# Fetch the first sixteen rows of each batch once, through a look-ahead buffer that serves both the group statistics and the first residual pair; re-split the statistics slots and batch loops to match

A Trainium2 kernel in raw Bass, reviewed for correctness before it was run.

## The reference

~~~python
import numpy as np
import jax
import jax.numpy as jnp
def _softmax(x, axis=-1):
    return jax.nn.softmax(x, axis=axis)
def _gelu(x):
    return jax.nn.gelu(x, approximate=True)
def _silu(x):
    return jax.nn.silu(x)
def _sigmoid(x):
    return jax.nn.sigmoid(x)
def _layernorm(x, axis=-1, eps=1e-5):
    m = jnp.mean(x, axis=axis, keepdims=True)
    v = jnp.var(x, axis=axis, keepdims=True)
    return (x - m) / jnp.sqrt(v + eps)
def _scatter_add(tgt, idx, src, axis=0):
    return tgt.at[idx].add(src)
def _segment_sum(src, seg, n):
    return jax.ops.segment_sum(src, seg, n)
kernel_name = 'mk_conv_preact_d1_conv_nhwc256_6165e3'
def setup_inputs(seed: int = 0):
    np.random.seed(seed)
    _w = jnp.asarray
    def _rec_inputs():
        import jax
        import jax.numpy as jnp
        _gk = jax.random.key(seed)
        x = 1.508e-05 + 1 * jax.random.normal(jax.random.fold_in(_gk, 1), (4, 256, 256, 256), jnp.float32)
        return x
    x = _rec_inputs()
    def _L0_conv_setup():
        import jax, jax.numpy as jnp
        import numpy as np
        DB4 = np.array([0.23037781330885523, 0.7148465705525415, 0.6308807679295904, -0.02798376941698385, -0.18703481171888114, 0.030841381835986965, 0.032883011666982945, -0.010597401784997278], dtype=np.float32)
        def _corr_valid(u, f):
            L = f.shape[0]
            B = int(np.prod(u.shape[:-1]))
            out = jax.lax.conv_general_dilated(u.reshape(B, 1, u.shape[-1]), f.reshape(1, 1, L), window_strides=(1,), padding='VALID', dimension_numbers=('NCW', 'OIW', 'NCW'))
            return out.reshape(u.shape[:-1] + (out.shape[-1],))
        def _recon_axis(s, w, h0, h1, axis):
            L = h0.shape[0]
            P = (L - 2) // 2 + 1
            x = jnp.stack([s, w])
            x = jnp.moveaxis(x, axis + 1, -1)
            N = x.shape[-1]
            x = jnp.concatenate([x[..., N - P:], x], axis=-1)[..., 1:]
            up = jnp.stack([jnp.zeros_like(x), x], axis=-1).reshape(x.shape[:-1] + (-1,))
            up = jnp.pad(up, [(0, 0)] * (up.ndim - 1) + [(0, 1)])
            y = _corr_valid(up[0], h0) + _corr_valid(up[1], h1)
            return jnp.moveaxis(y, -1, axis)
        key = jax.random.key(seed)
        x = jax.random.normal(key, (4, 256, 256, 256), dtype=jnp.float32)
        h = jnp.asarray(DB4)
        return {'x': x, 'h': h}
    _L0_conv_all = _L0_conv_setup()
    _L0_conv_in = {k: v for k, v in _L0_conv_all.items() if k in ('h', )}
    del _L0_conv_all
    return {
        "x": x,
        "L0_conv_h": _L0_conv_in["h"],
    }
def reference(x, L0_conv_h):
    import jax
    import jax.numpy as jnp
    def _L0_conv_ref(x, h):
        import jax, jax.numpy as jnp
        import numpy as np
        DB4 = np.array([0.23037781330885523, 0.7148465705525415, 0.6308807679295904, -0.02798376941698385, -0.18703481171888114, 0.030841381835986965, 0.032883011666982945, -0.010597401784997278], dtype=np.float32)
        def _corr_valid(u, f):
            L = f.shape[0]
            B = int(np.prod(u.shape[:-1]))
            out = jax.lax.conv_general_dilated(u.reshape(B, 1, u.shape[-1]), f.reshape(1, 1, L), window_strides=(1,), padding='VALID', dimension_numbers=('NCW', 'OIW', 'NCW'))
            return out.reshape(u.shape[:-1] + (out.shape[-1],))
        def _recon_axis(s, w, h0, h1, axis):
            L = h0.shape[0]
            P = (L - 2) // 2 + 1
            x = jnp.stack([s, w])
            x = jnp.moveaxis(x, axis + 1, -1)
            N = x.shape[-1]
            x = jnp.concatenate([x[..., N - P:], x], axis=-1)[..., 1:]
            up = jnp.stack([jnp.zeros_like(x), x], axis=-1).reshape(x.shape[:-1] + (-1,))
            up = jnp.pad(up, [(0, 0)] * (up.ndim - 1) + [(0, 1)])
            y = _corr_valid(up[0], h0) + _corr_valid(up[1], h1)
            return jnp.moveaxis(y, -1, axis)
        h0 = h[::-1]
        sign = jnp.where(jnp.arange(h.shape[0]) % 2 == 0, -1.0, 1.0).astype(h.dtype)
        h1 = sign * h
        out = x
        for axis in range(1, x.ndim):
            s, w = jnp.split(out, 2, axis=axis)
            out = _recon_axis(s, w, h0, h1, axis)
        return out
    def _gn(v, G=32, eps=1e-5):
        B_, H_, W_, C_ = v.shape
        g = v.reshape(B_, H_, W_, G, C_ // G)
        m = jnp.mean(g, axis=(1, 2, 4), keepdims=True)
        s = jnp.var(g, axis=(1, 2, 4), keepdims=True)
        return ((g - m) / jnp.sqrt(s + eps)).reshape(v.shape)
    def _ln_c(v, eps=1e-6):
        m = jnp.mean(v, axis=-1, keepdims=True)
        s = jnp.var(v, axis=-1, keepdims=True)
        return (v - m) / jnp.sqrt(s + eps)
    def _ln_t(v, eps=1e-5):
        m = jnp.mean(v, axis=-1, keepdims=True)
        s = jnp.var(v, axis=-1, keepdims=True)
        return (v - m) / jnp.sqrt(s + eps)
    def _to_tokens(v):
        B_, H_, W_, C_ = v.shape
        return v.reshape(B_, H_ * W_, C_)
    def _from_tokens(t, like):
        return t.reshape(like.shape)
    x = x + _L0_conv_ref(_gn(x), L0_conv_h)
    return x
_drawn_inputs = setup_inputs
def setup_inputs(seed=0):
    import zlib
    import numpy as np
    out = dict(_drawn_inputs(seed))
    spreads = {}
    factors = {}
    for name, (base, spread) in spreads.items():
        noise = np.random.default_rng([zlib.crc32(name.encode()), seed]).standard_normal(out[name].shape)
        drawn = base * np.exp(spread * noise) if base else spread * noise
        out[name] = jnp.asarray(drawn.astype(out[name].dtype))
    for name, factor in factors.items():
        out[name] = (out[name] * factor).astype(out[name].dtype)
    return out
~~~

## The kernel before

This version passed the check below.

~~~python
from contextlib import ExitStack
import numpy as np
import concourse.bass as bass
from concourse import mybir
P = 128
B, H, W, C = 4, 256, 256, 256
PAIRS = 128
TAPS = 8
GROUPS = 32
GC = C // GROUPS
EPS = 1e-5
CP = 4
CHUNKS = PAIRS // CP
ROWS = 2 * CP
WP = 4
TILES = PAIRS // WP
UNITS = 4
TPU = TILES // UNITS
UW = W // UNITS
HALO = TAPS - 2
N1 = (2 * WP + HALO) * ROWS
NC2 = P + HALO
RING = 8
QS = 4
POS = 32
PIECES = 4
ST_TILES = H * W // (P * POS)
UPB = CHUNKS * UNITS
FREE = 1
SLOTS = 2
SHARE = [0, 5, 5, 5, 5, 4, 4, 4]
assert 2 * ST_TILES == CHUNKS and 2 * UNITS == RING and sum(SHARE) == GROUPS
O_H, O_W = 0, 2 * ROWS
O_C = O_W + 2 * WP + HALO
O_S = O_C + NC2
NCOEF = O_S + 2
F32 = mybir.dt.float32
ALU = mybir.AluOpType
ACT = mybir.ActivationFunctionType
AX = mybir.AxisListType
def tap_table():
    t = np.zeros((P, TAPS, NCOEF), np.float32)
    def put(p, col, high, d):
        if 0 <= d < TAPS:
            if high:
                t[p, TAPS - 1 - d, col] = 1.0 if d % 2 == 0 else -1.0
            else:
                t[p, d, col] = 1.0
    for p in range(P):
        strip, rest = p % 2, p // 2
        hh, hi, wh, wi = rest // 32, rest // 8 % 4, rest // 4 % 2, rest % 4
        for phase in range(2):
            for n in range(ROWS):
                put(p, O_H + phase * ROWS + n, hh, n - 2 * hi + (0 if strip == phase else ROWS))
        for n in range(2 * WP + HALO):
            put(p, O_W + n, wh, n - 2 * wi)
        for n in range(NC2):
            put(p, O_C + n, p // 64, n - 2 * (p % 64))
    for i in range(TAPS):
        t[:, i, O_S] = 1.0
        t[:, i, O_S + 1] = 1.0 if i % 2 else -1.0
    return t
def group_masks():
    m = np.zeros((P, 2, GROUPS), np.float32)
    for ct in range(2):
        for p in range(P):
            c = (0 if p < 64 else 128) + 64 * ct + p % 64
            m[p, ct, c // GC] = 1.0
    return m
def wavelet_preact_kernel(nc, x, h, taps, gmask, out):
    x_rows = x.rearrange("b h w c -> (b h) (w c)")
    out_rows = out.rearrange("b h w c -> (b h) (w c)")
    x_strip = x.rearrange("b h (v t i) c -> i (b h v) t c", v=2, i=WP)
    x_strip_t = x.rearrange("b h (v t i) c -> t (b h v) i c", v=2, i=WP)
    x_stats = x.rearrange("b h w c -> (b h w c)").rearrange("(n p f) -> n p f", p=P, f=POS * C)
    with ExitStack() as ctx:
        def sb(name, shape):
            return ctx.enter_context(nc.sbuf_tensor(name, shape, F32))
        def sem(name):
            return ctx.enter_context(nc.semaphore(name))
        strip = sb("strip", [P, TILES, C])
        stats_in = [sb(f"stats_in{s}", [P, POS * C]) for s in range(2)]
        resid = [sb(f"resid{s}", [P, QS * C]) for s in range(RING)]
        y1 = [[sb(f"y1_{s}{ct}", [P, UW * ROWS]) for ct in range(2)] for s in range(2)]
        records = sb("records", [P, ST_TILES, GROUPS, 6])
        dev = sb("dev", [P, ST_TILES, GROUPS, 2])
        dev2 = sb("dev2", [P, ST_TILES, GROUPS, 2])
        taps_sb = sb("taps_sb", [P, TAPS, NCOEF])
        mask_sb = sb("mask_sb", [P, 2, GROUPS])
        h_sb = sb("h_sb", [P, TAPS])
        coef = [sb(f"coef{s}", [P, NCOEF]) for s in range(2)]
        m_hw = sb("m_hw", [P, 2, N1])
        ones = sb("ones", [P, P])
        part = sb("part", [P, GROUPS])
        gstat = sb("gstat", [P, 2, GROUPS])
        var_sb = sb("var_sb", [P, GROUPS])
        std_sb = sb("std_sb", [P, GROUPS])
        junk = sb("junk", [P, GROUPS])
        chan = sb("chan", [P, 2, 2])
        neg_mr = sb("neg_mr", [P, 2])
        row_sums = sb("row_sums", [P, 2, P])
        mean_lhs = sb("mean_lhs", [P, 2, 2, P])
        m_cr = sb("m_cr", [P, 2, NC2])
        means_w3 = sb("means_w3", [P, 2 * C])
        ps1 = [[ctx.enter_context(nc.psum_tensor(f"ps1_{s}{ct}", [P, 512], F32)) for ct in range(2)] for s in range(2)]
        ps2 = [ctx.enter_context(nc.psum_tensor(f"ps2_{s}", [P, 2, 512], F32)) for s in range(2)]
        consts_loaded = sem("consts_loaded")
        coef_ready = sem("coef_ready")
        dve_chain = sem("dve_chain")
        head_loaded = [sem(f"head_loaded{s}") for s in range(2)]
        last_loaded = [sem(f"last_loaded{s}") for s in range(2)]
        tail_loaded = [sem(f"tail_loaded{s}") for s in range(2)]
        head_used = sem("head_used")
        last_used = sem("last_used")
        stats_loaded = [sem(f"stats_loaded{s}") for s in range(2)]
        stats_used = [sem(f"stats_used{s}") for s in range(2)]
        resid_loaded = [sem(f"resid_loaded{s}") for s in range(RING)]
        stored = [sem(f"stored{s}") for s in range(RING)]
        hw_done = sem("hw_done")
        y1_ready = sem("y1_ready")
        c_done = sem("c_done")
        centred = sem("centred")
        wrapped = sem("wrapped")
        summed = sem("summed")
        part_ready = sem("part_ready")
        part_summed = sem("part_summed")
        var_ready = sem("var_ready")
        std_ready = sem("std_ready")
        mean_lhs_ready = sem("mean_lhs_ready")
        means_done = sem("means_done")
        norm_ready = sem("norm_ready")
        m_c = coef[1][:, O_C:O_C + NC2]
        HEAD = range(0, 2 * TPU)
        TAIL = range(2 * TPU, TILES - 1)
        LAST = TILES - 1
        block = ctx.enter_context(nc.Block())
        @block.sync
        def _(sp):
            sp.dma_start(taps_sb[:, :, :], taps).then_inc(consts_loaded, 16)
            sp.dma_start(mask_sb[:, :, :], gmask).then_inc(consts_loaded, 16)
            sp.dma_start(h_sb[:, :], h.partition_broadcast(P)).then_inc(consts_loaded, 16)
            for free in [hw_done, head_used, last_used] + stats_used:
                sp.sem_inc(free, FREE)
            def load_stats(tile, s, piece, uses):
                if piece == 0:
                    sp.wait_ge(stats_used[s], uses)
                n = POS * C // PIECES
                sp.dma_start(stats_in[s][:, piece * n:(piece + 1) * n],
                             x_stats[bass.ds(tile, 1), :, piece * n:(piece + 1) * n].rearrange("o p f -> (o p) f")
                             ).then_inc(stats_loaded[s], 16)
            with sp.Fori(0, ST_TILES // 2) as i:
                for s in range(2):
                    for piece in range(PIECES):
                        load_stats(i * 2 + s, s, piece, i + FREE)
            for piece in range(2):
                load_stats(ST_TILES, 0, piece, ST_TILES // 2 + FREE)
            def load_tiles(row, half, tiles, done):
                for hh in range(2):
                    for wi in range(WP):
                        p0 = hh * 64 + wi * 2 + half
                        sp.dma_start(strip[p0:p0 + 57:8, tiles.start:tiles.stop, :],
                                     x_strip[wi, bass.ds((row + hh * PAIRS) * 2, ROWS), tiles.start:tiles.stop, :]
                                     ).then_inc(done[half], 16)
            def load_last(row, half):
                for hh in range(2):
                    p0 = hh * 64 + half
                    sp.dma_start(strip[p0:p0 + 63:2, LAST, :],
                                 x_strip_t[LAST, bass.ds((row + hh * PAIRS) * 2, ROWS), :, :]
                                 ).then_inc(last_loaded[half], 16)
            def four_chunks(b, i, stats_now, stats_next, start=False):
                before = b * H + (PAIRS - CP)
                for c in range(4):
                    pair, j = divmod(c, 2)
                    row = b * H + i * (4 * CP) + c * CP
                    def load_resid(u):
                        s = j * UNITS + u
                        if not (start and pair == 0 and isinstance(b, int) and b == 0):
                            sp.wait_ge(stored[s], b * (8 * CHUNKS) + i * 32 + pair * 16)
                        src = x_rows[bass.ds(b * H + i * (4 * ROWS) + c * ROWS, ROWS), u * UW * C:(u + 1) * UW * C]
                        sp.dma_start(resid[s][:, :], src.rearrange("h (w f) -> w h f", w=16)
                                     ).then_inc(resid_loaded[s], 16)
                    def load_piece(half):
                        if j == 0 and stats_now:
                            load_stats(b * ST_TILES + i * 2 + (ST_TILES + pair), pair, 2 + half, None)
                        if j == 1 and stats_next[pair]:
                            load_stats(b * ST_TILES + i * 2 + (ST_TILES + pair + 1), 1 - pair, half,
                                       b * (ST_TILES // 2) + i + (ST_TILES // 2 + pair + FREE))
                    for u in range(2):
                        load_resid(u)
                    sp.wait_ge(head_used, b * CHUNKS + i * 4 + (c + FREE))
                    if start and c == 0:
                        load_tiles(before, 1, HEAD, head_loaded)
                    load_tiles(row, j, HEAD, head_loaded)
                    load_piece(0)
                    load_resid(2)
                    sp.wait_ge(last_used, b * CHUNKS + i * 4 + (c + FREE))
                    if start and c == 0:
                        load_last(before, 1)
                    load_last(row, j)
                    load_resid(3)
                    sp.wait_ge(hw_done, b * (2 * UPB) + i * (8 * UNITS) + (c * 2 * UNITS + FREE))
                    if start and c == 0:
                        load_tiles(before, 1, TAIL, tail_loaded)
                    load_tiles(row, j, TAIL, tail_loaded)
                    load_piece(1)
            four_chunks(0, 0, True, (True, True), start=True)
            with sp.Fori(1, CHUNKS // 4) as i:
                four_chunks(0, i, True, (True, True))
            with sp.Fori(1, B - 2) as b:
                four_chunks(b, 0, True, (True, True), start=True)
                with sp.Fori(1, CHUNKS // 4) as i:
                    four_chunks(b, i, True, (True, True))
            four_chunks(B - 2, 0, True, (True, True), start=True)
            with sp.Fori(1, CHUNKS // 4 - 1) as i:
                four_chunks(B - 2, i, True, (True, True))
            four_chunks(B - 2, CHUNKS // 4 - 1, True, (True, False))
            four_chunks(B - 1, 0, False, (False, False), start=True)
            with sp.Fori(1, CHUNKS // 4) as i:
                four_chunks(B - 1, i, False, (False, False))
        @block.gpsimd
        def _(pool):
            def centre(s, b, kk):
                pool.wait_ge(resid_loaded[s], b * (8 * CHUNKS) + kk * 16 + 16)
                r4 = resid[s][:, :].rearrange("p (n f) -> p n f", n=2)
                m4 = means_w3[:, :].rearrange("p (n f) -> p n f", n=1).broadcast_to([P, 2, 2 * C])
                nc.gpsimd.tensor_tensor(r4, r4, m4, ALU.add).then_inc(centred, 1)
            def store(s, b, kk):
                j, u = divmod(s, UNITS)
                pool.wait_ge(summed, b * (2 * UPB) + kk * (2 * RING) + (2 * s + 2 + SLOTS))
                dst = out_rows[bass.ds(b * H + kk * (2 * ROWS) + j * ROWS, ROWS), u * UW * C:(u + 1) * UW * C]
                pool.dma_start(dst.rearrange("h (w f) -> w h f", w=16), resid[s][:, :]).then_inc(stored[s], 16)
            with pool.Fori(0, B) as b:
                pool.wait_ge(norm_ready, b + 1)
                for s in range(UNITS):
                    centre(s, b, 0)
                with pool.Fori(0, CHUNKS // 2 - 1) as kk:
                    for s in range(RING):
                        if s < UNITS:
                            centre(s + UNITS, b, kk)
                        else:
                            centre(s - UNITS, b, kk + 1)
                        store(s, b, kk)
                for s in range(RING):
                    if s < UNITS:
                        centre(s + UNITS, b, CHUNKS // 2 - 1)
                    store(s, b, CHUNKS // 2 - 1)
            for s in range(RING):
                pool.wait_ge(stored[s], 16 * B * CHUNKS // 2)
        @block.tensor
        def _(pe):
            pe.wait_ge(coef_ready, 1)
            def rows_width(j, b, kk):
                phase, u = divmod(j, UNITS)
                first = u * TPU
                full = [(t, 0, N1, (t - first) * 2 * WP * ROWS) for t in range(first, first + TPU - 1)]
                edge = (first + TPU - 1, 0, 2 * WP * ROWS, (TPU - 1) * 2 * WP * ROWS)
                halo = ((first - 1) % TILES, 2 * WP * ROWS, N1, 0)
                def product(ct, what, start, stop):
                    t, a, z, at = what
                    return nc.tensor.matmul(ps1[j % 2][ct][:, at:at + z - a], strip[:, t, ct * P:(ct + 1) * P],
                                            m_hw[:, phase, a:z], start=start, stop=stop, skip_group_check=True)
                even = b * (CHUNKS // 2) + kk + 1
                odd = b * (CHUNKS // 2 + 1) + kk + (1 if phase == 0 else 2)
                def strips_in(loaded, per_strip):
                    if phase == 0:
                        pe.wait_ge(loaded[0], even * per_strip)
                    pe.wait_ge(loaded[1], odd * per_strip)
                if u == 0:
                    strips_in(head_loaded, 16 * 2 * WP)
                elif u == 2:
                    strips_in(tail_loaded, 16 * 2 * WP)
                if u == 0:
                    for ct in range(2):
                        for n, what in enumerate(full + [edge]):
                            product(ct, what, n == 0, False)
                    strips_in(last_loaded, 32)
                    for ct in range(2):
                        product(ct, halo, False, True).then_inc(hw_done, 1)
                    return
                lead, rest = (halo, full + [edge]) if u < 3 else (edge, [halo] + full)
                for ct in range(2):
                    mm = product(ct, lead, True, False)
                if u == 2:
                    mm.then_inc(head_used, 1)
                if u == 3:
                    mm.then_inc(last_used, 1)
                for ct in range(2):
                    for n, what in enumerate(rest):
                        mm = product(ct, what, False, n == len(rest) - 1)
                    mm.then_inc(hw_done, 1)
            def channel_product(o, data, m):
                nc.tensor.matmul(o[:, 0:NC2], data[0], m[0], start=True, stop=False, skip_group_check=True)
                return nc.tensor.matmul(o[:, P:P + NC2], data[1], m[1], start=False, stop=True, skip_group_check=True)
            def channels(j, b, kk):
                if j == 0:
                    pe.wait_ge(norm_ready, b + 1)
                pe.wait_ge(y1_ready, b * (2 * UPB) + kk * (2 * RING) + (2 * j + 2))
                for half in range(SLOTS):
                    pe.wait_ge(summed, b * (2 * UPB) + kk * (2 * RING) + (2 * j + half + 1))
                    for n in range(2):
                        q = 2 * half + n
                        mm = channel_product(ps2[half][:, n, :],
                                             [y1[j % 2][ct][:, q * P:(q + 1) * P] for ct in range(2)],
                                             [m_cr[:, ct, :] for ct in range(2)])
                    mm.then_inc(c_done, 1)
            with pe.Fori(0, B) as b:
                rows_width(0, b, 0)
                pe.wait_ge(summed, b * (2 * UPB) + SLOTS)
                for n in range(2):
                    pe.wait_ge(part_ready, b * 2 + (n + 1))
                    nc.tensor.matmul(ps2[0][:, 0, n * GROUPS:(n + 1) * GROUPS], ones[:, :], part[:, :], start=True, stop=True
                                     ).then_inc(part_summed, 1)
                pe.wait_ge(mean_lhs_ready, b + 1)
                for a in range(2):
                    mm = channel_product(ps2[1][:, a, :], [mean_lhs[:, ct, a, :] for ct in range(2)], [m_c, m_c])
                mm.then_inc(means_done, 1)
                with pe.Fori(0, CHUNKS // 2 - 1) as kk:
                    for j in range(RING):
                        if j < RING - 1:
                            rows_width(j + 1, b, kk)
                        else:
                            rows_width(0, b, kk + 1)
                        channels(j, b, kk)
                for j in range(RING):
                    if j < RING - 1:
                        rows_width(j + 1, b, CHUNKS // 2 - 1)
                    channels(j, b, CHUNKS // 2 - 1)
        @block.scalar
        def _(act):
            with act.Fori(0, B) as b:
                act.wait_ge(var_ready, b + 1)
                nc.scalar.activation(std_sb[:, :], var_sb[:, :], ACT.Sqrt).then_inc(std_ready, 1)
                with act.Fori(0, CHUNKS // 2) as kk:
                    for j in range(RING):
                        for ct in range(2):
                            act.wait_ge(hw_done, b * (2 * UPB) + kk * (2 * RING) + (2 * j + ct + 1 + FREE))
                            for z in range(2):
                                src = ps1[j % 2][ct][64 * z:64 * z + 64, :]
                                dst = y1[j % 2][z][64 * ct:64 * ct + 64, :]
                                last = nc.scalar.activation(dst.rearrange("p (q w h) -> p q w h", q=QS, h=ROWS),
                                                            src.rearrange("p (w q h) -> p q w h", q=QS, h=ROWS),
                                                            ACT.Copy)
                            last.then_inc(y1_ready, 1)
        @block.vector
        def _(dve):
            count = [0]
            def link(ins):
                count[0] += 1
                ins.then_inc(dve_chain, 1)
                dve.wait_ge(dve_chain, count[0])
            dve.wait_ge(consts_loaded, 48)
            link(nc.vector.memset(ones[:, :], 1.0 / (2 * ST_TILES * P)))
            link(nc.vector.tensor_scalar(coef[0][:, :], taps_sb[:, 0, :], h_sb[:, 0:1], None, ALU.mult))
            for i in range(1, TAPS):
                link(nc.vector.scalar_tensor_tensor(out=coef[i % 2][:, :], in0=taps_sb[:, i, :], scalar=h_sb[:, i:i + 1],
                                                    in1=coef[(i + 1) % 2][:, :], op0=ALU.mult, op1=ALU.add))
            NW = 2 * WP + HALO
            for phase in range(2):
                a_w = coef[1][:, O_W:O_W + NW].rearrange("p (w o) -> p w o", o=1).broadcast_to([P, NW, ROWS])
                a_h = coef[1][:, O_H + phase * ROWS:O_H + (phase + 1) * ROWS].rearrange("p (o h) -> p o h", o=1
                                                                                        ).broadcast_to([P, NW, ROWS])
                link(nc.vector.tensor_tensor(m_hw[:, phase, :].rearrange("p (w h) -> p w h", h=ROWS), a_w, a_h, ALU.mult))
            for a in range(2):
                for e in range(2):
                    link(nc.vector.tensor_scalar(row_sums[:, a, e:P:2], ones[:, 0:P // 2], float(2 * ST_TILES * P),
                                                 coef[1][:, O_S + e:O_S + e + 1], ALU.mult, ALU.mult))
                link(nc.vector.tensor_scalar(row_sums[:, a, :], row_sums[:, a, :], coef[1][:, O_S + a:O_S + a + 1],
                                             None, ALU.mult))
            SETUP = count[0]
            nc.vector.memset(junk[:, :], 0.0).then_inc(coef_ready, 1)
            nc.vector.memset(dev[:, 0, 0, :], 0.0).then_inc(summed, SLOTS)
            def group_stats(s, k, g0, g1, loads, last):
                if g0 == 0:
                    dve.wait_ge(stats_loaded[s], loads)
                view = stats_in[s][:, :].rearrange("p (s c) -> p s c", c=C)
                for g in range(g0, g1):
                    ins = nc.vector.bn_stats(records[:, bass.ds(k, 1), g, :].rearrange("p o f -> p (o f)"),
                                             view[:, :, g * GC:(g + 1) * GC])
                if last:
                    ins.then_inc(stats_used[s], 1)
            def finish_stats(b):
                n = [0]
                CHAIN = 18
                def link(ins):
                    n[0] += 1
                    ins.then_inc(dve_chain, 1)
                    dve.wait_ge(dve_chain, b * CHAIN + (SETUP + n[0]))
                for s in range(2):
                    dve.wait_ge(stats_used[s], b * (ST_TILES // 2) + (ST_TILES // 2 + FREE))
                rec = records[:, :, :, :].rearrange("p k g (s r) -> p r k g s", r=3)
                means, sq = rec[:, 1], rec[:, 2]
                nc.vector.tensor_reduce(part[:, :], means.rearrange("p k g s -> p g k s"), AX.XY, ALU.add
                                        ).then_inc(part_ready, 1)
                dve.wait_ge(part_summed, b * 2 + 1)
                link(nc.vector.tensor_copy(gstat[:, 0, :], ps2[0][:, 0, 0:GROUPS]))
                mean_b = gstat[:, 0:1, :].rearrange("p o (g e) -> p o g e", e=1).broadcast_to([P, ST_TILES, GROUPS, 2])
                link(nc.vector.tensor_tensor(dev[:, :, :, :], means, mean_b, ALU.subtract))
                d1, d2 = (v[:, :, :, :].rearrange("p k g s -> p (k g s)") for v in (dev, dev2))
                link(nc.vector.scalar_tensor_tensor(out=d2, in0=d1, scalar=float(POS * GC // 2), in1=d1,
                                                    op0=ALU.mult, op1=ALU.mult))
                link(nc.vector.tensor_tensor(dev[:, :, :, :], dev2[:, :, :, :], sq, ALU.add))
                nc.vector.tensor_reduce(part[:, :], dev[:, :, :, :].rearrange("p k g s -> p g k s"), AX.XY, ALU.add
                                        ).then_inc(part_ready, 1)
                dve.wait_ge(part_summed, b * 2 + 2)
                nc.vector.tensor_scalar(var_sb[:, :], ps2[0][:, 0, GROUPS:2 * GROUPS], 2.0 / (POS * GC), EPS,
                                        ALU.mult, ALU.add).then_inc(var_ready, 1)
                dve.wait_ge(std_ready, b + 1)
                r0, vr, r = std_sb[:, :], junk[:, :], gstat[:, 1, :]
                link(nc.vector.reciprocal(r0, std_sb[:, :]))
                link(nc.vector.tensor_tensor(vr, var_sb[:, :], r0, ALU.mult))
                link(nc.vector.tensor_tensor(vr, vr, r0, ALU.mult))
                link(nc.vector.tensor_scalar(vr, vr, -0.5, 1.5, ALU.mult, ALU.add))
                link(nc.vector.tensor_tensor(r, r0, vr, ALU.mult))
                for ct in range(2):
                    for v in range(2):
                        link(nc.vector.tensor_tensor_reduce(junk[:, :], gstat[:, v, :], mask_sb[:, ct, :], 1.0, 0.0,
                                                            ALU.mult, ALU.add, chan[:, ct, v:v + 1]))
                    link(nc.vector.scalar_tensor_tensor(out=neg_mr[:, ct:ct + 1], in0=chan[:, ct, 0:1], scalar=-1.0,
                                                        in1=chan[:, ct, 1:2], op0=ALU.mult, op1=ALU.mult))
                    for a in range(2):
                        ins = nc.vector.tensor_scalar(mean_lhs[:, ct, a, :], row_sums[:, a, :], neg_mr[:, ct:ct + 1],
                                                      None, ALU.mult)
                    link(nc.vector.tensor_scalar(m_cr[:, ct, :], m_c, chan[:, ct, 1:2], None, ALU.mult))
                nc.vector.memset(junk[:, 1:2], 0.0).then_inc(mean_lhs_ready, 1)
                dve.wait_ge(means_done, b + 1)
                w3 = means_w3[:, :].rearrange("p (a c) -> p a c", c=C)
                link(nc.vector.tensor_copy(w3, ps2[1][:, :, 0:C]))
                nc.vector.tensor_tensor(w3[:, :, 0:HALO], ps2[1][:, :, C:C + HALO], w3[:, :, 0:HALO], ALU.add
                                        ).then_inc(norm_ready, 1)
                assert n[0] == CHAIN
            with dve.Fori(0, ST_TILES // 2) as i:
                for s in range(2):
                    group_stats(s, i * 2 + s, 0, GROUPS, i * (16 * PIECES) + 16 * PIECES, True)
            def batch(b, ahead):
                finish_stats(b)
                with dve.Fori(0, CHUNKS // 4) as i:
                    for unit in range(2 * RING):
                        pair, s = divmod(unit, RING)
                        dve.wait_ge(centred, b * UPB + i * (2 * RING) + (unit + 1))
                        for half in range(SLOTS):
                            r = resid[s][:, half * 2 * C:(half + 1) * 2 * C].rearrange("p (q c) -> p q c", c=C)
                            count_halves = b * (2 * UPB) + i * (4 * RING) + (2 * unit + half + 1)
                            dve.wait_ge(c_done, count_halves)
                            nc.vector.tensor_tensor(r[:, :, 0:HALO], ps2[half][:, :, C:C + HALO], r[:, :, 0:HALO], ALU.add
                                                    ).then_inc(wrapped, 1)
                            dve.wait_ge(wrapped, count_halves)
                            nc.vector.tensor_tensor(r, ps2[half][:, :, 0:C], r, ALU.add).then_inc(summed, 1)
                        if ahead and SHARE[s]:
                            g0 = sum(SHARE[:s])
                            group_stats(pair, i * 2 + pair, g0, g0 + SHARE[s],
                                        b * (8 * PIECES * ST_TILES) + i * (16 * PIECES)
                                        + 16 * PIECES * (ST_TILES // 2 + 1), s == RING - 1)
            with dve.Fori(0, B - 1) as b:
                batch(b, True)
            batch(B - 1, False)
def kernel(**inputs):
    import numpy as _np
    import concourse.bacc as _bacc
    from concourse import mybir as _mybir
    from concourse.bass_utils import run_bass_kernel_spmd as _run
    nc = _bacc.Bacc("TRN2", target_bir_lowering=False, num_devices=1)
    arrays, args = {}, []
    host = {"x": inputs["x"], "L0_conv_h": inputs["L0_conv_h"], "taps": tap_table(), "gmask": group_masks()}
    for name, a in host.items():
        a = _np.ascontiguousarray(a)
        arrays[f"in_{name}_dram"] = a
        args.append(nc.dram_tensor(f"in_{name}_dram", a.shape, _mybir.dt.from_np(a.dtype), kind="ExternalInput").ap())
    args.append(nc.dram_tensor("out_0_dram", (B, H, W, C), _mybir.dt.from_np(_np.dtype("float32")),
                               kind="ExternalOutput").ap())
    wavelet_preact_kernel(nc, *args)
    r = _run(nc, [arrays], core_ids=[0])
    return r.results[0]["out_0_dram"]
~~~

## The change

The first statistics tile of a batch and the residual rows of its first chunk pair are the same sixteen image rows, so they are now fetched once into `resid_ahead` instead of twice. The Vector engine takes that tile's `bn_stats` from this buffer as the sixteenth record. GpSimd then centres the first pair out of it into the `resid` ring, so at a batch start the loading queue no longer waits for the previous batch's last stores. The other fifteen tiles go through the two `stats_in` slots, eight and seven uses per batch (`USES`), and the SP, GpSimd and Vector loops are peeled at batch start and end accordingly.

~~~diff
--- before.py
+++ after.py
@@ -28,9 +28,10 @@
 UPB = CHUNKS * UNITS
 FREE = 1
 SLOTS = 2
 SHARE = [0, 5, 5, 5, 5, 4, 4, 4]
-assert 2 * ST_TILES == CHUNKS and 2 * UNITS == RING and sum(SHARE) == GROUPS
+USES = [ST_TILES // 2, ST_TILES // 2 - 1]
+assert ROWS * W * 2 == P * POS and 2 * ST_TILES == CHUNKS and 2 * UNITS == RING and sum(SHARE) == GROUPS
 O_H, O_W = 0, 2 * ROWS
 O_C = O_W + 2 * WP + HALO
 O_S = O_C + NC2
 NCOEF = O_S + 2
@@ -79,8 +80,9 @@
         def sem(name):
             return ctx.enter_context(nc.semaphore(name))
         strip = sb("strip", [P, TILES, C])
         stats_in = [sb(f"stats_in{s}", [P, POS * C]) for s in range(2)]
+        resid_ahead = sb("resid_ahead", [P, RING * QS * C])
         resid = [sb(f"resid{s}", [P, QS * C]) for s in range(RING)]
         y1 = [[sb(f"y1_{s}{ct}", [P, UW * ROWS]) for ct in range(2)] for s in range(2)]
         records = sb("records", [P, ST_TILES, GROUPS, 6])
         dev = sb("dev", [P, ST_TILES, GROUPS, 2])
@@ -114,8 +116,10 @@
         last_used = sem("last_used")
         stats_loaded = [sem(f"stats_loaded{s}") for s in range(2)]
         stats_used = [sem(f"stats_used{s}") for s in range(2)]
         resid_loaded = [sem(f"resid_loaded{s}") for s in range(RING)]
+        ahead_loaded = sem("ahead_loaded")
+        ahead_counted = sem("ahead_counted")
         stored = [sem(f"stored{s}") for s in range(RING)]
         hw_done = sem("hw_done")
         y1_ready = sem("y1_ready")
         c_done = sem("c_done")
@@ -147,14 +151,25 @@
                 n = POS * C // PIECES
                 sp.dma_start(stats_in[s][:, piece * n:(piece + 1) * n],
                              x_stats[bass.ds(tile, 1), :, piece * n:(piece + 1) * n].rearrange("o p f -> (o p) f")
                              ).then_inc(stats_loaded[s], 16)
-            with sp.Fori(0, ST_TILES // 2) as i:
+            def load_ahead(b, quarter):
+                for s in range(2 * quarter, 2 * quarter + 2):
+                    j, u = divmod(s, UNITS)
+                    n = QS * C
+                    sp.dma_start(resid_ahead[:, s * n:(s + 1) * n],
+                                 x_rows[bass.ds(b * H + j * ROWS, ROWS), u * UW * C:(u + 1) * UW * C]
+                                 .rearrange("h (w f) -> w h f", w=16)).then_inc(ahead_loaded, 16)
+            with sp.Fori(0, USES[1]) as i:
                 for s in range(2):
                     for piece in range(PIECES):
-                        load_stats(i * 2 + s, s, piece, i + FREE)
+                        load_stats(i * 2 + (s + 1), s, piece, i + FREE)
+            for piece in range(PIECES):
+                load_stats(ST_TILES - 1, 0, piece, USES[1] + FREE)
+            for quarter in range(4):
+                load_ahead(0, quarter)
             for piece in range(2):
-                load_stats(ST_TILES, 0, piece, ST_TILES // 2 + FREE)
+                load_stats(ST_TILES + 1, 0, piece, USES[0] + FREE)
             def load_tiles(row, half, tiles, done):
                 for hh in range(2):
                     for wi in range(WP):
                         p0 = hh * 64 + wi * 2 + half
@@ -166,26 +181,35 @@
                     p0 = hh * 64 + half
                     sp.dma_start(strip[p0:p0 + 63:2, LAST, :],
                                  x_strip_t[LAST, bass.ds((row + hh * PAIRS) * 2, ROWS), :, :]
                                  ).then_inc(last_loaded[half], 16)
-            def four_chunks(b, i, stats_now, stats_next, start=False):
+            def four_chunks(b, i, start=False, end=False):
                 before = b * H + (PAIRS - CP)
                 for c in range(4):
                     pair, j = divmod(c, 2)
                     row = b * H + i * (4 * CP) + c * CP
                     def load_resid(u):
+                        if start and pair == 0:
+                            return
                         s = j * UNITS + u
-                        if not (start and pair == 0 and isinstance(b, int) and b == 0):
-                            sp.wait_ge(stored[s], b * (8 * CHUNKS) + i * 32 + pair * 16)
+                        sp.wait_ge(stored[s], b * (8 * CHUNKS) + i * 32 + pair * 16)
                         src = x_rows[bass.ds(b * H + i * (4 * ROWS) + c * ROWS, ROWS), u * UW * C:(u + 1) * UW * C]
                         sp.dma_start(resid[s][:, :], src.rearrange("h (w f) -> w h f", w=16)
                                      ).then_inc(resid_loaded[s], 16)
                     def load_piece(half):
-                        if j == 0 and stats_now:
-                            load_stats(b * ST_TILES + i * 2 + (ST_TILES + pair), pair, 2 + half, None)
-                        if j == 1 and stats_next[pair]:
-                            load_stats(b * ST_TILES + i * 2 + (ST_TILES + pair + 1), 1 - pair, half,
-                                       b * (ST_TILES // 2) + i + (ST_TILES // 2 + pair + FREE))
+                        last = isinstance(b, int) and b == B - 1
+                        following = not (isinstance(b, int) and b == B - 2)
+                        if last:
+                            return
+                        if end and c in (1, 2):
+                            if c == 1 and half == 0:
+                                sp.wait_ge(centred, b * UPB + RING)
+                            load_ahead(b + 1, 2 * (c - 1) + half)
+                        elif j == 0:
+                            load_stats(b * ST_TILES + i * 2 + (ST_TILES + pair + 1), pair, 2 + half, None)
+                        elif not end or following:
+                            uses = b * USES[1 - pair] + i + (USES[1 - pair] + pair + FREE)
+                            load_stats(b * ST_TILES + i * 2 + (ST_TILES + pair + 2), 1 - pair, half, uses)
                     for u in range(2):
                         load_resid(u)
                     sp.wait_ge(head_used, b * CHUNKS + i * 4 + (c + FREE))
                     if start and c == 0:
@@ -202,49 +226,55 @@
                     if start and c == 0:
                         load_tiles(before, 1, TAIL, tail_loaded)
                     load_tiles(row, j, TAIL, tail_loaded)
                     load_piece(1)
-            four_chunks(0, 0, True, (True, True), start=True)
-            with sp.Fori(1, CHUNKS // 4) as i:
-                four_chunks(0, i, True, (True, True))
-            with sp.Fori(1, B - 2) as b:
-                four_chunks(b, 0, True, (True, True), start=True)
-                with sp.Fori(1, CHUNKS // 4) as i:
-                    four_chunks(b, i, True, (True, True))
-            four_chunks(B - 2, 0, True, (True, True), start=True)
-            with sp.Fori(1, CHUNKS // 4 - 1) as i:
-                four_chunks(B - 2, i, True, (True, True))
-            four_chunks(B - 2, CHUNKS // 4 - 1, True, (True, False))
-            four_chunks(B - 1, 0, False, (False, False), start=True)
-            with sp.Fori(1, CHUNKS // 4) as i:
-                four_chunks(B - 1, i, False, (False, False))
+            def batch(b):
+                four_chunks(b, 0, start=True)
+                with sp.Fori(1, CHUNKS // 4 - 1) as i:
+                    four_chunks(b, i)
+                four_chunks(b, CHUNKS // 4 - 1, end=True)
+            with sp.Fori(0, B - 2) as b:
+                batch(b)
+            batch(B - 2)
+            batch(B - 1)
         @block.gpsimd
         def _(pool):
             def centre(s, b, kk):
-                pool.wait_ge(resid_loaded[s], b * (8 * CHUNKS) + kk * 16 + 16)
-                r4 = resid[s][:, :].rearrange("p (n f) -> p n f", n=2)
-                m4 = means_w3[:, :].rearrange("p (n f) -> p n f", n=1).broadcast_to([P, 2, 2 * C])
-                nc.gpsimd.tensor_tensor(r4, r4, m4, ALU.add).then_inc(centred, 1)
+                out = resid[s][:, :]
+                if isinstance(kk, int) and kk == 0:
+                    pool.wait_ge(ahead_loaded, (b + 1) * (16 * RING))
+                    if not (isinstance(b, int) and b == 0):
+                        pool.wait_ge(stored[s], b * (8 * CHUNKS))
+                    src = resid_ahead[:, s * QS * C:(s + 1) * QS * C]
+                else:
+                    pool.wait_ge(resid_loaded[s], b * (8 * (CHUNKS - 2)) + kk * 16)
+                    src = out
+                o3, i3 = (v.rearrange("p (n f) -> p n f", n=2) for v in (out, src))
+                m3 = means_w3[:, :].rearrange("p (n f) -> p n f", n=1).broadcast_to([P, 2, 2 * C])
+                nc.gpsimd.tensor_tensor(o3, i3, m3, ALU.add).then_inc(centred, 1)
             def store(s, b, kk):
                 j, u = divmod(s, UNITS)
                 pool.wait_ge(summed, b * (2 * UPB) + kk * (2 * RING) + (2 * s + 2 + SLOTS))
                 dst = out_rows[bass.ds(b * H + kk * (2 * ROWS) + j * ROWS, ROWS), u * UW * C:(u + 1) * UW * C]
                 pool.dma_start(dst.rearrange("h (w f) -> w h f", w=16), resid[s][:, :]).then_inc(stored[s], 16)
-            with pool.Fori(0, B) as b:
+            def pair_steps(b, kk):
+                for s in range(RING):
+                    if s < UNITS:
+                        centre(s + UNITS, b, kk)
+                    elif not (isinstance(kk, int) and kk == CHUNKS // 2 - 1):
+                        centre(s - UNITS, b, kk + 1)
+                    store(s, b, kk)
+            def batch(b):
                 pool.wait_ge(norm_ready, b + 1)
                 for s in range(UNITS):
                     centre(s, b, 0)
-                with pool.Fori(0, CHUNKS // 2 - 1) as kk:
-                    for s in range(RING):
-                        if s < UNITS:
-                            centre(s + UNITS, b, kk)
-                        else:
-                            centre(s - UNITS, b, kk + 1)
-                        store(s, b, kk)
-                for s in range(RING):
-                    if s < UNITS:
-                        centre(s + UNITS, b, CHUNKS // 2 - 1)
-                    store(s, b, CHUNKS // 2 - 1)
+                pair_steps(b, 0)
+                with pool.Fori(1, CHUNKS // 2 - 1) as kk:
+                    pair_steps(b, kk)
+                pair_steps(b, CHUNKS // 2 - 1)
+            batch(0)
+            with pool.Fori(1, B) as b:
+                batch(b)
             for s in range(RING):
                 pool.wait_ge(stored[s], 16 * B * CHUNKS // 2)
         @block.tensor
         def _(pe):
@@ -369,25 +399,27 @@
             SETUP = count[0]
             nc.vector.memset(junk[:, :], 0.0).then_inc(coef_ready, 1)
             nc.vector.memset(dev[:, 0, 0, :], 0.0).then_inc(summed, SLOTS)
             def group_stats(s, k, g0, g1, loads, last):
+                source = [*stats_in, resid_ahead][s]
                 if g0 == 0:
-                    dve.wait_ge(stats_loaded[s], loads)
-                view = stats_in[s][:, :].rearrange("p (s c) -> p s c", c=C)
+                    dve.wait_ge(ahead_loaded if s == 2 else stats_loaded[s], loads)
+                view = source[:, :].rearrange("p (s c) -> p s c", c=C)
                 for g in range(g0, g1):
                     ins = nc.vector.bn_stats(records[:, bass.ds(k, 1), g, :].rearrange("p o f -> p (o f)"),
                                              view[:, :, g * GC:(g + 1) * GC])
                 if last:
-                    ins.then_inc(stats_used[s], 1)
+                    ins.then_inc(ahead_counted if s == 2 else stats_used[s], 1)
             def finish_stats(b):
                 n = [0]
                 CHAIN = 18
                 def link(ins):
                     n[0] += 1
                     ins.then_inc(dve_chain, 1)
                     dve.wait_ge(dve_chain, b * CHAIN + (SETUP + n[0]))
                 for s in range(2):
-                    dve.wait_ge(stats_used[s], b * (ST_TILES // 2) + (ST_TILES // 2 + FREE))
+                    dve.wait_ge(stats_used[s], b * USES[s] + (USES[s] + FREE))
+                dve.wait_ge(ahead_counted, b + 1)
                 rec = records[:, :, :, :].rearrange("p k g (s r) -> p r k g s", r=3)
                 means, sq = rec[:, 1], rec[:, 2]
                 nc.vector.tensor_reduce(part[:, :], means.rearrange("p k g s -> p g k s"), AX.XY, ALU.add
                                         ).then_inc(part_ready, 1)
@@ -427,33 +459,41 @@
                 link(nc.vector.tensor_copy(w3, ps2[1][:, :, 0:C]))
                 nc.vector.tensor_tensor(w3[:, :, 0:HALO], ps2[1][:, :, C:C + HALO], w3[:, :, 0:HALO], ALU.add
                                         ).then_inc(norm_ready, 1)
                 assert n[0] == CHAIN
-            with dve.Fori(0, ST_TILES // 2) as i:
+            with dve.Fori(0, USES[1]) as i:
                 for s in range(2):
                     group_stats(s, i * 2 + s, 0, GROUPS, i * (16 * PIECES) + 16 * PIECES, True)
-            def batch(b, ahead):
+            group_stats(0, ST_TILES - 2, 0, GROUPS, USES[0] * 16 * PIECES, True)
+            group_stats(2, ST_TILES - 1, 0, GROUPS, 16 * RING, True)
+            def two_pairs(b, i, end=False):
+                for unit in range(2 * RING):
+                    pair, s = divmod(unit, RING)
+                    dve.wait_ge(centred, b * UPB + i * (2 * RING) + (unit + 1))
+                    for half in range(SLOTS):
+                        r = resid[s][:, half * 2 * C:(half + 1) * 2 * C].rearrange("p (q c) -> p q c", c=C)
+                        halves = b * (2 * UPB) + i * (4 * RING) + (2 * unit + half + 1)
+                        dve.wait_ge(c_done, halves)
+                        nc.vector.tensor_tensor(r[:, :, 0:HALO], ps2[half][:, :, C:C + HALO], r[:, :, 0:HALO], ALU.add
+                                                ).then_inc(wrapped, 1)
+                        dve.wait_ge(wrapped, halves)
+                        nc.vector.tensor_tensor(r, ps2[half][:, :, 0:C], r, ALU.add).then_inc(summed, 1)
+                    if not (isinstance(b, int) and b == B - 1) and SHARE[s]:
+                        g0 = sum(SHARE[:s])
+                        if end and pair == 1:
+                            group_stats(2, ST_TILES - 1, g0, g0 + SHARE[s], (b + 2) * (16 * RING), s == RING - 1)
+                        else:
+                            group_stats(pair, i * 2 + pair, g0, g0 + SHARE[s],
+                                        b * (16 * PIECES * USES[pair]) + i * (16 * PIECES)
+                                        + 16 * PIECES * (USES[pair] + 1), s == RING - 1)
+            def batch(b):
                 finish_stats(b)
-                with dve.Fori(0, CHUNKS // 4) as i:
-                    for unit in range(2 * RING):
-                        pair, s = divmod(unit, RING)
-                        dve.wait_ge(centred, b * UPB + i * (2 * RING) + (unit + 1))
-                        for half in range(SLOTS):
-                            r = resid[s][:, half * 2 * C:(half + 1) * 2 * C].rearrange("p (q c) -> p q c", c=C)
-                            count_halves = b * (2 * UPB) + i * (4 * RING) + (2 * unit + half + 1)
-                            dve.wait_ge(c_done, count_halves)
-                            nc.vector.tensor_tensor(r[:, :, 0:HALO], ps2[half][:, :, C:C + HALO], r[:, :, 0:HALO], ALU.add
-                                                    ).then_inc(wrapped, 1)
-                            dve.wait_ge(wrapped, count_halves)
-                            nc.vector.tensor_tensor(r, ps2[half][:, :, 0:C], r, ALU.add).then_inc(summed, 1)
-                        if ahead and SHARE[s]:
-                            g0 = sum(SHARE[:s])
-                            group_stats(pair, i * 2 + pair, g0, g0 + SHARE[s],
-                                        b * (8 * PIECES * ST_TILES) + i * (16 * PIECES)
-                                        + 16 * PIECES * (ST_TILES // 2 + 1), s == RING - 1)
+                with dve.Fori(0, CHUNKS // 4 - 1) as i:
+                    two_pairs(b, i)
+                two_pairs(b, CHUNKS // 4 - 1, end=True)
             with dve.Fori(0, B - 1) as b:
-                batch(b, True)
-            batch(B - 1, False)
+                batch(b)
+            batch(B - 1)
 def kernel(**inputs):
     import numpy as _np
     import concourse.bacc as _bacc
     from concourse import mybir as _mybir
~~~

## The check

The check is the build for the chip, then a run in the instruction-level simulator with its race detector on. The run must end, and the outputs must be finite and agree with the reference within bounds. The ways it can end:

A. it passes
B. a data race: two accesses to the same memory (SBUF, PSUM or DRAM) that nothing orders, a PSUM bank conflict among them
C. a semaphore race: a wait that different increments can meet, or an increment or clear that is not ordered with a wait and can change what the wait sees
D. deadlock or hang: instructions wait on each other for ever, whether the build finds the cycle, the simulator stops, or the run times out
E. NaN or inf turns up in an output or on the way
F. wrong values: finite, but they differ from the reference by more than the check allows
G. a read of memory that was never written or still holds another tile's data, or an access out of bounds
H. the build refuses the kernel: no space, an operand or instruction that the hardware rules do not allow, or a check of the builder such as low-precision accumulation
I. the chip stops the program with an error

## The review, before the run

**Space.** `resid_ahead` adds 8192 floats, 32 KiB per partition. `strip`, `stats_in`, `resid_ahead` and `resid` take 163840 B. `y1`, `records`, `dev` and `dev2` bring this to 192512 B, and the small tensors add about 15.3 kB. The total is about 207.8 kB. The Trainium skill's SBUF page gives about 208 KiB (212992 B) usable on trn2, so it fits with roughly 5 kB left. This margin deserves the least trust.

**Same bytes for both uses.** A statistics tile is 128*32 = 4096 positions, which is 16 rows. Two residual row blocks are 2*8*256 = 4096 positions, and the new assert states this. Each slot `s` holds 4 positions x 256 channels per partition. The `(s c)` view therefore gives 32 positions, and each record still counts 256 elements. Record order does not matter to the reductions.

**`resid_ahead`.**
- SP writes it with eight DMAs per batch, 128 increments in all.
- Vector waits 128 in the prologue and `(b + 2) * (16 * RING)` at the end of batch b. GpSimd waits `(b + 1) * (16 * RING)`.
- Refill waits `centred >= b * UPB + RING`, which means all eight kk=0 centres have completed.
- The earlier Vector reads precede those centres through `ahead_counted`, `finish_stats` and `norm_ready`, so the refill is ordered after both readers.
- Quarters are 0 and 1 at c=1, 2 and 3 at c=2. The last is issued where the old pieces 2 and 3 of the sixteenth tile were, so no new cycle appears.

**`resid` ring.**
- At kk=0 GpSimd writes `resid[s]` after `stored[s] >= b * 256`. That covers all 16 stores of each earlier batch. Batch 0 has nothing to wait for.
- SP's kk=1 load waits `b*256 + 16`.
- SP now loads 15 times per batch, 240 increments. `b * (8 * (CHUNKS - 2)) + kk * 16` matches: kk=1 needs `b*240 + 16`.
- Each (s, kk) is centred once, still 128 per batch and in unit order. `pair_steps(b, 0)` takes s=4..7 from the look-ahead and s=0..3 of kk=1 from the ring. kk=15 skips the next pair.

**Statistics slots.**
- Prologue: tiles 1..14 alternate slots and tile 15 goes to slot 0 after `stats_used[0] >= 8`. Vector consumes k=0..13, then 14 at `stats_loaded[0] >= 512`, then 15 from the look-ahead.
- Batch b, step kk uses tile kk+1 in slot kk%2. The waits are `512b + 64i + 576` for slot 0 and `448b + 64i + 512` for slot 1, exactly the issued totals.
- Reuse for the next step waits `7b + i + 8` (slot 1) and `8b + i + 10` (slot 0). Both equal finished uses plus `FREE`.
- At the end group, c=0 loads the rest of tile 15 and c=3 starts tile 1 of batch b+2 after `8b + 17`. For b=2 `following` is false and c=3 loads nothing. The highest tile index is 63.
- `finish_stats(3)` needs 33, 29 and `ahead_counted` 4. The increments give 1+32, 1+28 and 4.

**Removed waits.** SP no longer waits on stores at batch start. Strip reloads still wait on `head_used`, `last_used` and `hw_done`, each counting all earlier chunks, so no strip protection depended on the dropped wait. PE and ACT code is unchanged, and PE order still places `rows_width(0, b, 0)` behind the last `channels` of the previous batch.

**Deadlock.** At the end group Vector blocks on the look-ahead only at kk=15, s=1, after its sums. SP reaches quarter 3 on `hw_done` through chunk 29 and on kk=14 stores, and neither depends on that blocked work. The `centred` wait at c=1 was satisfied long before.

**Shapes.** The DMA into a column slice pairs [128,1024] with [16,8,1024]. `load_last` already splits a strided partition dim the same way. The GpSimd operands are all [128,2,512]. Integer and symbolic `b`, `kk` are told apart by `isinstance`, and every peeled call passes the intended kind.

**Numerics.** The same data goes through the same formulas.

Chances: A 88%, B 3%, C 2%, D 2%, E 0.5%, F 1.5%, G 0.5%, H 2%, I 0.5%.

Forecast: A.

## The result

The version passed the check.

## Which parts matter

Each of these was run through the same check:

- the change without its part at lines 380 to 455 (from `ins.then_inc(stats_used[s], 1)`) of the kernel before: deadlocked ("DeadlockException: Deadlock detected! / simulate(): machine quiescent with 10 timeline(s) still parked — deadlock: /   core 0 I-3515: parked on SemWait { wait: SyncWait { sync_type: semaphore, id: 145, ant_name: Some("norm_ready"), wait_mode: sem_ge_imm, wait_value: Some(1), wait_reg: None }, receive_overhead_ns: 8 }")

## Why

**The shared buffer `resid_ahead`.** SP writes it with eight DMAs per batch, 128 increments of `ahead_loaded`. Vector waits 128 in the prologue and `(b + 2) * (16 * RING)` at the end of batch b. GpSimd waits `(b + 1) * (16 * RING)`.

The refill comes after `sp.wait_ge(centred, b * UPB + RING)`. The first eight centres of a batch are the kk=0 ones: s=0..3 in `batch`, then s=4..7 in `pair_steps(b, 0)`. So that count covers every GpSimd read of the buffer. Those centres wait on `norm_ready`, which comes after `dve.wait_ge(ahead_counted, b + 1)`, so Vector's reads are covered too. By that point SP has also passed `stored` waits for all eight slots that lie behind the same centres, so the `centred` wait is already met there and states the ordering directly (from reading, not run).

**The ring `resid`.** At a batch start GpSimd itself now writes the slot. `pool.wait_ge(stored[s], b * (8 * CHUNKS))` holds it until all 16 stores of each earlier batch are complete, 256 increments per batch. Without that line the write could meet a store still reading the slot (not run).

SP now makes 15 loads per slot and batch, 240 increments, and the wait is `b * (8 * (CHUNKS - 2)) + kk * 16`. Keeping the old 256 per batch would ask for 272 at b=1, kk=1, when 256 had been issued. The next load needs the store behind that centre, so the kernel would stop (not run).

**The statistics slots.** Slot 0 has eight uses per batch and slot 1 has seven. Vector's waits in the batches are `512b + 64i + 576` and `448b + 64i + 512`, which are the totals SP has issued for those tiles. The reuse waits, `8b + i + 10` and `7b + i + 8`, are the finished uses plus `FREE`. `finish_stats(3)` needs 33, 29 and 4. The code gives 1+8+24, 1+7+21 and 1+3.

**The run with a part left out.** It keeps Vector's old schedule beside the new loader, and it deadlocked. In code order:

- Vector's old prologue reaches i=7, s=1 and waits for `stats_loaded[1]` at 7*64 + 64 = 512.
- SP's new prologue gave slot 1 only seven tiles, 448. Its next slot 1 load is `load_piece(0)` at c=1 of `four_chunks(0, 0)`, behind the wait for `head_used` at 2.
- PE raises `head_used` to 2 only in `rows_width` with u=2. Before that comes its wait on `part_ready`, which Vector gives in `finish_stats`, after its prologue.

Vector therefore waits for SP, SP for PE, and PE for Vector. The printed `norm_ready` wait for 1 lies downstream of this ring. It fits `pool.wait_ge(norm_ready, b + 1)` with b=0, though the message names no engine and the ring itself is read from the code.

In the full version Vector takes i=0..6 from both slots, then `group_stats(0, ST_TILES - 2, ...)` at 512 on slot 0, then the look-ahead at 128. SP has issued all of these before `four_chunks`.

**Space.** The printed tensors come to about 207.8 kB per partition, and the build accepted them.

**Not settled.** The left-out run shows that SP's new counts cannot go in without Vector's. It does not test the `centred` wait, the `stored` wait or the 240-per-batch count one by one; for those there is the passing run, and the arithmetic is from reading. No timing is shown, so whether the single fetch saves time is open.

## On a chip

A simulator pass does not show how DMA completions interleave on a chip. The Trainium skill's page "DMA: Bandwidth & Descriptors" says a wait can pass early when a later DMA in flight feeds the same semaphore; by the code, each wait on `ahead_loaded`, `resid_loaded` and `stats_loaded` is for the full total issued so far, with the next load held back until the data is used. Speed on the chip rests on nothing shown.

## The review in hindsight

The forecast was right. The deciding step was counting both sides of each semaphore with the new uneven split: "Prologue: tiles 1..14 alternate slots and tile 15 goes to slot 0", then the waits of 512 and 576 checked as "exactly the issued totals". That is the area the left-out run breaks: with Vector's old schedule, slot 1 is asked for 512 when 448 has been issued.

The review's ordering for the refill, `centred` first and `ahead_counted` behind it, also holds when the centres are counted out.

It named space as the place deserving the least trust. The sum was right and the build accepted it. The deadlock paragraph examined only the end group; the prologue, where the left-out run stops, was covered by its counts in the slots paragraph but not followed there as a chain from Vector to SP to PE.

## What to carry to other kernels

When a change takes one tile out of a rotation of slots, recount per slot on both the loading and the consuming engine: uses per batch, first and last trip, and every wait that carries a per-batch multiplier. The left-out run shows that in this kernel a consumer still counting the old split stops in its prologue. The parked wait a deadlock message prints may be downstream, so follow the waits in code order to find the ring.
